# A change to a kernel

A Trainium2 kernel in raw Bass. Each change is traced through the code before it is run; then its result is given, and at the end why.

## The inputs

From the reference program:

~~~python
kernel_name = 'mk_xattn_ffn_d4_seqx_r4_e07c26'
~~~

The reference program's inputs, by name, type and shape:

~~~text
x: float32 [2, 1024, 256]
ctx_1024: float32 [2, 77, 256]
mask_BxSxS2_bk1: bool [2, 1024, 77]
mask_BxS2_bk0: bool [2, 77]
L0_xattn_Wq: float32 [16, 16, 64]
L0_xattn_bq: float32 [16, 64]
L0_xattn_Wk: float32 [16, 16, 64]
L0_xattn_bk: float32 [16, 64]
L0_xattn_Wv: float32 [16, 16, 64]
L0_xattn_bv: float32 [16, 64]
L0_xattn_Wo: float32 [256, 1024]
L0_xattn_bo: float32 [256]
L0_ffn_router_w: float32 [64, 256]
L0_ffn_w_gate: float32 [64, 256, 192]
L0_ffn_w_up: float32 [64, 256, 192]
L0_ffn_w_down: float32 [64, 192, 256]
L0_ffn_ws_gate_up: float32 [256, 384]
L0_ffn_ws_down: float32 [192, 256]
L1_xattn_Wq: float32 [256, 256]
L1_xattn_bq: float32 [256]
L1_xattn_Wk: float32 [256, 256]
L1_xattn_bk: float32 [256]
L1_xattn_Wv: float32 [256, 256]
L1_xattn_bv: float32 [256]
L1_xattn_Wo: float32 [256, 256]
L1_xattn_bo: float32 [256]
L1_ffn_wqkv: float32 [2, 256, 1536]
L1_ffn_q_scale: float32 [2, 64]
L1_ffn_k_scale: float32 [2, 64]
L1_ffn_wo: float32 [2, 512, 256]
L1_ffn_ln_g: float32 [2, 256]
L1_ffn_ln_b: float32 [2, 256]
L1_ffn_w1: float32 [2, 256, 1364]
L1_ffn_b1: float32 [2, 1364]
L1_ffn_w2: float32 [2, 682, 256]
L1_ffn_b2: float32 [2, 256]
L2_xattn_Wq: float32 [256, 256]
L2_xattn_bq: float32 [256]
L2_xattn_Wk: float32 [256, 256]
L2_xattn_bk: float32 [256]
L2_xattn_Wv: float32 [256, 256]
L2_xattn_bv: float32 [256]
L2_xattn_Wo: float32 [256, 256]
L2_xattn_bo: float32 [256]
L2_ffn_Wg: float32 [256, 8]
L2_ffn_W1: float32 [8, 256, 1024]
L2_ffn_b1: float32 [8, 1024]
L2_ffn_W2: float32 [8, 1024, 256]
L2_ffn_b2: float32 [8, 256]
L3_xattn_Wq: float32 [256, 1024]
L3_xattn_Wkv: float32 [256, 2048]
L3_xattn_Wo: float32 [1024, 256]
L3_xattn_bo: float32 [256]
L3_ffn_Wg: float32 [256, 8]
L3_ffn_bg: float32 [8]
L3_ffn_W1: float32 [8, 256, 1024]
L3_ffn_b1: float32 [8, 1024]
L3_ffn_W2: float32 [8, 1024, 256]
L3_ffn_b2: float32 [8, 256]
~~~

## The kernel

This version passes the check below. Parts that the changes do not touch are left out, as marked.

~~~python
from contextlib import ExitStack
import numpy as np
import concourse.bass as bass
from concourse import mybir
F32 = mybir.dt.float32
BF16 = mybir.dt.bfloat16
U8 = mybir.dt.uint8
U32 = mybir.dt.uint32
I32 = mybir.dt.int32
ALU = mybir.AluOpType
ACT = mybir.ActivationFunctionType
AX = mybir.AxisListType.X
P = 128
B, S, D = 2, 1024, 256
# ... lines 15 to 17 left out
DC = D // P
# ... lines 19 to 59 left out
    def bank(self, name, width=512):
# ... lines 61 to 90 left out
def load_second_weights(k, sp):
    d = k.second_inputs
    for t, n in zip(second_weights(k), ("wk", "wv", "wq", "wo", "bk", "bv", "bq", "bo")):
        sp.dma_start(t, d[n].rearrange("(c p) n -> p c n", p=P) if n in ("wk", "wv") else d[n]).then_inc(k.second_in, 16)
# ... lines 95 to 204 left out
def load_x(nc, k, block, after=None):
# ... lines 206 to 210 left out
def fourth_attention(nc, k, d):
# ... lines 212 to 218 left out
    with ExitStack() as ctx:
# ... lines 220 to 236 left out
        turned_ps, out_ps = s.bank("turned"), s.bank("out")
        score_ps = [s.bank(f"score{g}") for g in range(NG)]
        pt_ps = [s.bank(f"pt{g}") for g in range(3)]
        x_ps, logit_ps, pos_ps = turned_ps[:, 0:D], out_ps[:, D:D + E], score_ps[2][:, 448:448 + E]
# ... lines 241 to 243 left out
        maxed, exped, inverted, scaled, p_turned, p_copied, mixed, added = (
# ... lines 245 to 254 left out
        with nc.Block(no_gpsimd_drain=True) as block:
# ... lines 256 to 454 left out
            def _(act):
# ... lines 456 to 469 left out
                def copy_p(t):
                    if t >= 2:
                        act.wait_ge(mixed, t - 1)
                    for q, cs in enumerate(QUADS):
                        act.wait_ge(p_turned, 3 * t + q + 1)
                        whole_cs = [c for c in cs if PROB_CHUNKS[c][1] == P]
                        last = nc.scalar.copy(probs_t[t % 2][:, whole_cs[0]:whole_cs[-1] + 1, :], pt_ps[q][:, 0:len(whole_cs) * P].rearrange("p (c n) -> p c n", n=P))
                        for c in cs:
                            n = PROB_CHUNKS[c][1]
                            if n < P:
                                last = nc.scalar.copy(probs_t[t % 2][0:n, c, :], pt_ps[q][0:n, (c - cs[0]) * P:(c - cs[0] + 1) * P])
                        last.then_inc(p_copied, 1)
# ... lines 482 to 494 left out
            def _(pe):
# ... lines 496 to 505 left out
                def score(t, g):
# ... lines 507 to 513 left out
                    for c in range(DC):
                        last = nc.tensor.matmul(heads(score_ps[g], h0, h1), xn_t[t % 2][:, c, :], fold[:, b, h0:h1, c, :],
                                                start=c == 0, stop=c == DC - 1, skip_group_check=True)
                    last.then_inc(scored, 1)
                def turn_p(t):
                    pe.wait_ge(scaled, t + 1)
                    for q, cs in enumerate(QUADS):
                        if t >= 1:
                            pe.wait_ge(p_copied, 3 * (t - 1) + q + 1)
                        for c in cs:
                            c0, n = PROB_CHUNKS[c]
                            last = nc.tensor.transpose(pt_ps[q][0:n, (c - cs[0]) * P:(c - cs[0] + 1) * P], probs[t % 2][:, c0:c0 + n], k.ident[:, :])
                        last.then_inc(p_turned, 1)
                def mix(t):
# ... lines 528 to 536 left out
                    nc.tensor.matmul(out_ps[:, 0:D], k.ones3[:, :], c3[:, :], start=True, stop=False, skip_group_check=True)
                    for q, cs in enumerate(QUADS):
                        pe.wait_ge(p_copied, 3 * t + q + 1)
                        for c in cs:
                            n = PROB_CHUNKS[c][1]
                            last = nc.tensor.matmul(out_ps[:, 0:D], probs_t[t % 2][0:n, c, :], vw[0:n, b, c, :], start=False, stop=c == NC - 1, skip_group_check=True)
# ... lines 543 to 551 left out
                def route_x(t):
# ... lines 553 to 558 left out
                    for c in range(DC):
                        last = nc.tensor.matmul(logit_ps, rows_t[t % 2][:, c, :], ahead.wr[:, c, :], start=c == 0, stop=c == DC - 1, skip_group_check=True)
                    last.then_inc(routed, 1)
                def count(t):
# ... lines 563 to 567 left out
                    nc.tensor.matmul(pos_ps, before16[:, :], chosen[t % 2][:, :], start=True, stop=False, skip_group_check=True)
                    nc.tensor.matmul(pos_ps, k.ones[:, :], sofar[t % 3][:, :], start=False, stop=True, skip_group_check=True).then_inc(counted, 1)
# ... lines 570 to 573 left out
                nc.tensor.matmul(pos_ps, k.ones[:, :], sofar[T % 3][:, :], start=True, stop=True, skip_group_check=True).then_inc(totalled, 1)
# ... lines 575 to 581 left out
        self.zero_rows = P if tile == P else tile
M0 = Experts("m0", 64, 8, 192, 128, P, 64, ACT.Silu, 4)
M2 = Experts("m2", 8, 2, 1024, 538, 90, 48, ACT.Gelu_apprx_tanh, 8)
M3 = Experts("m3", 8, 2, 1024, None, P, 2 * T + 7, ACT.Gelu, 8)
M3.stride = B * S
M3.rows = (M3.e - 1) * B * S + 40 * P
NOWHERE = 100000.0
PAYLOAD = 288
IDS, WEIGHTS, TOKEN = slice(D, D + 8), slice(D + 8, D + 16), slice(D + 16, D + 17)
SUM_ROWS = 2560
WIDE_PAYLOAD = D + 8
SLOTS, SLOT_WEIGHTS, DROP_TO = slice(D, D + 2), slice(D + 2, D + 4), slice(D + 4, D + 5)
TOP_EPS = 1e-12
TABLE_STEPS = 17
EARLY = 3
PROB_CHUNKS = [(c, min(P, 16 * J - c)) for c in range(0, 16 * J, P)]
HEADS_OF = [(c0 // J, (c0 + n - 1) // J + 1) for c0, n in PROB_CHUNKS]
# ... lines 599 to 605 stand in the diff
    HJ = 16 * J
    ahead = k.ahead = Ahead(k, m, md)
    R = len(ahead.rows)
    with ExitStack() as ctx:
        old, old_runs = begin_stage(k)
        s = Scope(k, ctx, name)
        fold, values = s.sb("fold", [P, 16, B, J]), s.sb("values", [P, B, len(PROB_CHUNKS), WIDE])
        drop, masked = s.sb("drop", [P, T, J], U8), s.sb("masked", [P, 6 * J])
        c3, none3, bo3 = s.sb("c3", [3, 16 * B * J], BF16), s.sb("none3", [3, WIDE_OUT], BF16), s.sb("bo3", [3, D], BF16)
        wp = s.sb("wp", [P, DC, D])
        wk, bk, bks, bv = s.sb("wk", [P, DC, P]), s.sb("bk", [P, 8]), s.sb("bks", [P, 8]), s.sb("bv", [P, 8])
        wq, wv, bq = s.sb("wq", [P, 8, P]), s.sb("wv", [P, 8, P]), s.sb("bq", [P, 8, 16])
        wo, bo, kt = s.sb("wo", [P, 8, D]), s.sb("bo", [1, D]), s.sb("kt", [P, 8, B * J])
        crow, crest = s.pair("crow", [16, B * J]), s.sb("crest", [16, B * J])
        cpart = [s.sb(f"cpart{i}", [16, B * J], BF16) for i in range(3)]
        brow, brest = s.pair("brow", [1, D]), s.sb("brest", [1, D])
        bpart = [s.sb(f"bpart{i}", [1, D], BF16) for i in range(3)]
# ... lines 623 to 636 left out
        turned_ps, out_ps = s.bank("turned"), s.bank("out")
        score_ps = [s.bank(f"score{g}") for g in range(3)]
        pt_ps = [s.bank(f"pt{g}") for g in range(3)]
        k_in, q_in, values_in, mask_in, wo_in, x_in = s.sem("kin"), s.sem("qin"), s.sem("valuesin"), s.sem("maskin"), s.sem("woin"), s.sems("xin", T // 2)
        chain, kt_made, kt_copied, fold_made, fold_copied = (s.sem(n) for n in ("chain", "ktmade", "ktcopied", "foldmade", "foldcopied"))
        rows_made, rows_copied, wp_made, wp_copied, split, parts_in = (s.sem(n) for n in ("rowsmade", "rowscopied", "wpmade", "wpcopied", "split", "partsin"))
# ... lines 643 to 646 left out
        p_turned, p_copied, valued, inverted, unloaded = s.sem("pturned"), s.sem("pcopied"), s.sem("valued"), s.sem("inverted"), s.sem("unloaded")
# ... lines 648 to 657 left out
        gu_ps, shared_ps = [(score_ps[0], score_ps[1], pt_ps[0]), (pt_ps[1], pt_ps[2], out_ps)], [turned_ps, score_ps[2]]
# ... lines 659 to 661 left out
        with nc.Block(no_gpsimd_drain=True) as block:
            @block.sync
            def _(sp):
# ... lines 665 to 671 left out
                sp.dma_start(wq[:, :, :], d["wq"]).then_inc(q_in, 16)
                load_x(0)
                sp.dma_start(drop[:, :, :], d["mask"].rearrange("(t p) j -> p t j", p=P)).then_inc(mask_in, 16)
                sp.dma_start(wv[:, :, :], d["wv"]).then_inc(wo_in, 16)
                sp.dma_start(bv[:, :], d["bv"]).then_inc(wo_in, 16)
                sp.dma_start(bo[:, :], d["bo"]).then_inc(wo_in, 16)
                sp.dma_start(wo[:, :, :], d["wo"]).then_inc(wo_in, 16)
                sp.wait_ge(split, 5)
                for i in range(3):
                    sp.dma_start(parts_dram[i], cpart[i][:, :]).then_inc(parts_out, 16)
                sp.wait_ge(parts_out, 48)
                sp.dma_start(c3[:, :], parts_dram.rearrange("i h n -> i (h n)")).then_inc(parts_in, 16)
                sp.dma_start(values[:, :, :, :], d["values"]).then_inc(values_in, 16)
                load_x(1)
                ahead.load_router(sp)
                for p in range(2, T // 2):
                    load_x(p)
# ... lines 689 to 703 stand in the diff
                for i, total in enumerate(ahead.sums):
                    for c in range(0 if i else SUM_ROWS // 512 - 1, SUM_ROWS // 512):
                        sp.dma_start(total[c * 512:(c + 1) * 512, :].rearrange("(p a) d -> p (a d)", p=P), k.zeros[:, 0:4 * D]).then_inc(ahead.sum_zeroed, 16)
                for q in range(len(ahead.wgu)):
                    ahead.load_gate_up(sp, q)
                ahead.wait_scattered(sp)
                for q in range(len(ahead.xb)):
                    ahead.load_rows(sp, q)
                sp.wait_ge(ahead.sum_zeroed, 16 * 16)
                for p in range(T // 2):
                    sp.wait_ge(shared_added, p + 1)
                    sp.dma_start(ahead.sums[0][1 + 2 * p * P:1 + 2 * (p + 1) * P, :].rearrange("(t p) d -> p t d", p=P),
                                 k.x[:, 2 * p:2 * p + 2, :]).then_inc(ahead.x_stored, 16)
            @block.gpsimd
            def _(pool):
                def power_x(p):
# ... lines 720 to 735 left out
                for c in range(1, T + 2):
                    for p in STAT_PAIRS.get(c - 1, ()):
# ... lines 738 to 743 left out
            def _(dve):
# ... lines 745 to 747 left out
                    nc.vector.memset(rows[:, D:PAYLOAD], 0.0)
                dve.wait_ge(k.constants_in, 96)
                nc.vector.tensor_copy(before16[:, :], k.before[:, :])
                nc.vector.tensor_scalar(ends[:, :], k.iota[:, 0:E], -float(m.stride), NOWHERE, ALU.mult, ALU.add).then_inc(ends_made, 1)
                nc.vector.memset(sofar[0][:, :], 0.0).then_inc(rows_copied, 1)
                dve.wait_ge(rows_made, 1)
                nc.vector.tensor_copy(crow[0][:, :], out_ps[0:16, 0:B * J]).then_inc(rows_copied, 1)
                done = 0
                def then(ins):
                    nonlocal done
                    done += 1
                    ins.then_inc(split, 1)
                    dve.wait_ge(split, done)
                dve.wait_ge(rows_copied, 2)
                then(nc.vector.tensor_copy(cpart[0][:, :], crow[0][:, :]))
                then(nc.vector.tensor_tensor(crest[:, :], crow[0][:, :], cpart[0][:, :], ALU.subtract))
# ... lines 764 to 780 stand in the diff
                def aggr(t):
                    dve.wait_ge(x_stat, 3 * t + 1)
                    nc.vector.bn_aggr(k.mv[:, t, :], k.stats[:, t, :]).then_inc(x_stat, 1)
                def eps(t):
                    dve.wait_ge(x_stat, 3 * t + 2)
                    nc.vector.tensor_scalar(k.var[:, t:t + 1], k.mv[:, t, 1:2], LN_EPS, None, ALU.add).then_inc(x_stat, 1)
                def norm(t):
                    dve.wait_ge(x_powered, t // 2 + 1)
                    if t >= 2:
                        dve.wait_ge(turned, t - 1)
                    nc.vector.tensor_scalar(xn[t % 2][:, :], k.x[:, t, :], k.mv[:, t, 0:1], k.rstd[:, t:t + 1],
                                            ALU.subtract, ALU.mult).then_inc(normed, 1)
                def mask(t, g):
                    h0, h1 = HEAD_GROUPS[g]
                    if t == 0 and g == 0:
                        dve.wait_ge(mask_in, 16)
                        dve.wait_ge(chain, 1)
# ... lines 798 to 816 left out
                def add(t):
                    dve.wait_ge(y_made, t + 1)
                    nc.vector.tensor_tensor(k.x[:, t, :], k.x[:, t, :], pt_ps[2][:, D:2 * D], ALU.add).then_inc(added, 1)
# ... lines 820 to 894 left out
                def stats_pair(p):
                    for t in range(2 * p, 2 * p + 2):
                        stats(t)
                        aggr(t)
                        eps(t)
                stats_pair(0)
                norm(0)
                norm(1)
                for c in range(-1, T + 2):
                    at(c - 1, add)
                    at(c - 2, rank_sum)
                    at(c - 1, add_stats)
                    at(c - 2, rank_index)
                    at(c - 1, add_aggr)
                    at(c - 2, rank_float)
                    at(c - 1, add_eps)
                    at(c - 2, place_room)
                    at(c - 2, carry_names)
                    at(c - 2, place_pos)
                    at(c - 2, carry_total)
# ... lines 915 to 938 stand in the diff
                    at(c - 1, rank_shift)
                    at(c - 1, rank_chosen)
                def hide(c):
                    ps = gu_ps[c % 2]
                    dve.wait_ge(gated, c + 1)
                    if c >= 2:
                        dve.wait_ge(shared_y, 2 * (c - 1))
                    nc.vector.tensor_tensor(hid_rest[c % 2][:, :], gate_rest[c % 2][:, :], ps[2][0:REST, :], ALU.mult)
                    nc.vector.tensor_tensor(hid[c % 2][:, :], gate[c % 2][:, :], ps[0][:, :], ALU.mult).then_inc(hidden, 1)
                hide(0)
                hide(1)
                def add_shared(p):
                    dve.wait_ge(shared_y, p + 1)
                    xs = k.x[:, 2 * p:2 * p + 2, :].rearrange("p t d -> p (t d)")
                    nc.vector.tensor_tensor(xs, xs, shared_ps[p % 2][:, :], ALU.add).then_inc(shared_added, 1)
                for c in range(T // 4):
                    if c >= 2:
# ... lines 956 to 960 left out
            def _(act):
# ... lines 962 to 967 left out
                for h in range(16):
                    act.wait_ge(fold_made, h + 1)
                    nc.scalar.copy(fold[:, h, :, :].rearrange("p b j -> p (b j)"), pt_ps[h % 3][:, 0:B * J]).then_inc(fold_copied, 1)
                def copy_x(t):
# ... lines 972 to 974 left out
                    nc.scalar.copy(xn_t[t % 2][:, :, :], turned_ps[:, 0:D].rearrange("p (c n) -> p c n", c=DC)).then_inc(copied, 1)
# ... lines 976 to 985 left out
                def copy_p(t):
                    if t >= 2:
                        act.wait_ge(valued, t - 1)
                    for q, cs in enumerate(QUADS):
                        act.wait_ge(p_turned, 3 * t + q + 1)
                        whole = [c for c in cs if PROB_CHUNKS[c][1] == P]
                        last = nc.scalar.copy(probs_t[t % 2][:, whole[0]:whole[-1] + 1, :], pt_ps[q][:, 0:len(whole) * P].rearrange("p (c n) -> p c n", n=P))
                        for c in cs:
                            n = PROB_CHUNKS[c][1]
                            if n < P:
                                last = nc.scalar.copy(probs_t[t % 2][0:n, c, :], pt_ps[q][0:n, (c - cs[0]) * P:(c - cs[0] + 1) * P])
                        last.then_inc(p_copied, 1)
                def copy_o(t):
# ... lines 999 to 1001 left out
                    nc.scalar.copy(o_t[t % 2][:, :, :], turned_ps[:, 0:D].rearrange("p (c n) -> p c n", c=DC)).then_inc(o_copied, 1)
                def recopy(t):
                    act.wait_ge(returned, t + 1)
                    nc.scalar.copy(ahead.xn_t[:, :, t * P:(t + 1) * P], turned_ps[:, 0:D].rearrange("p (c n) -> p c n", c=DC)).then_inc(recopied, 1)
# ... lines 1006 to 1034 left out
                    gate_shared(c)
            @block.tensor
            def _(pe):
                pe.wait_ge(k.constants_in, 96)
                pe.wait_ge(k_in, 32)
                for i in range(8):
                    if i >= 3:
                        pe.wait_ge(kt_copied, i - 2)
                    r0, c = 32 * (i % 4), i // 4
                    nc.tensor.matmul(score_ps[i % 3][:, 0:B * J], wk[r0:r0 + 32, c, :], k.ctx_t[r0:r0 + 32, c, :], start=True, stop=True).then_inc(kt_made, 1)
                pe.wait_ge(kt_copied, 8)
                pe.wait_ge(q_in, 32)
                for i in range(8):
                    last = nc.tensor.matmul(out_ps[0:16, 0:B * J], bq[:, i, :], kt[:, i, :], start=i == 0, stop=i == 7)
                last.then_inc(rows_made, 1)
                for h in range(16):
                    if h >= 3:
# ... lines 1052 to 1065 stand in the diff
                    if t >= 1:
                        pe.wait_ge(copied, t)
                    if t >= 3:
                        pe.wait_ge(o_copied, t - 2)
                    for c in range(DC):
                        last = nc.tensor.transpose(turned_ps[:, c * P:(c + 1) * P], xn[t % 2][:, c * P:(c + 1) * P], k.ident[:, :])
                    last.then_inc(turned, 1)
                def score(t, g):
                    b, (h0, h1) = t // TB, HEAD_GROUPS[g]
                    if t == 0 and g == 0:
                        pe.wait_ge(fold_copied, 16)
                        pe.wait_ge(parts_in, 16)
                    if g == 0:
                        pe.wait_ge(copied, t + 1)
                    if t >= 1:
                        pe.wait_ge(exped, NG * (t - 1) + g + 1)
                    if g == 2 and t >= 3:
                        pe.wait_ge(picking, 4 * (t - 3) + 2)
                    nc.tensor.matmul(heads(score_ps[g], h0, h1), k.ones3[:, :],
                                     c3[:, :].rearrange("i (h b j) -> i h b j", h=16, b=B)[:, h0:h1, b, :], start=True, stop=False, skip_group_check=True)
                    for c in range(DC):
                        hs = [h for h in range(h0, h1) if h // 8 == c]
                        if hs:
                            last = nc.tensor.matmul(heads(score_ps[g], h0, h1)[:, hs[0] - h0:hs[-1] + 1 - h0, :], xn_t[t % 2][:, c, :],
# ... lines 1090 to 1096 stand in the diff
                        if t >= 1:
                            pe.wait_ge(p_copied, 3 * (t - 1) + q + 1)
                        if q == 2 and t >= 1:
                            pe.wait_ge(added, t)
                        for c in cs:
                            c0, n = PROB_CHUNKS[c]
                            last = nc.tensor.transpose(pt_ps[q][0:n, (c - cs[0]) * P:(c - cs[0] + 1) * P], probs[t % 2][:, c0:c0 + n], k.ident[:, :])
                        last.then_inc(p_turned, 1)
                def value(t):
                    b = t // TB
                    if t == 0:
                        pe.wait_ge(rows_copied, 3)
                        pe.wait_ge(values_in, 16)
                    if t >= 1:
                        pe.wait_ge(unloaded, t)
                    if t >= 2:
                        pe.wait_ge(logged, t - 1)
                    nc.tensor.matmul(out_ps[:, 0:WIDE_OUT], k.ones3[:, :], none3[:, :], start=True, stop=False, skip_group_check=True)
                    for q, cs in enumerate(QUADS):
                        pe.wait_ge(p_copied, 3 * t + q + 1)
                        for c in cs:
                            (c0, n), (h0, h1) = PROB_CHUNKS[c], HEADS_OF[c]
                            last = nc.tensor.matmul(out_ps[:, 17 * h0:17 * h0 + WIDE], probs_t[t % 2][0:n, c, :], values[0:n, b, c, :],
                                                    start=False, stop=True, skip_group_check=True)
                    last.then_inc(valued, 1)
                def turn_o(t):
                    pe.wait_ge(unloaded, t + 1)
                    pe.wait_ge(copied, min(t + 2, T - 1) + 1)
                    if t >= 1:
                        pe.wait_ge(recopied, t)
                    for c in range(DC):
                        last = nc.tensor.transpose(turned_ps[:, c * P:(c + 1) * P], o[t % 2][:, c * P:(c + 1) * P], k.ident[:, :])
# ... lines 1129 to 1140 stand in the diff
                def return_x(t):
                    pe.wait_ge(renormed, t + 1)
                    pe.wait_ge(o_copied, t + 1)
                    pe.wait_ge(copied, min(t + 3, T - 1) + 1)
                    for c in range(DC):
                        last = nc.tensor.transpose(turned_ps[:, c * P:(c + 1) * P], ahead.rows[t % R][:, c * P:(c + 1) * P], k.ident[:, :])
                    last.then_inc(returned, 1)
                def count(t):
                    pe.wait_ge(ranked, 3 * (t + 1))
                    if t >= 1:
                        pe.wait_ge(summed, t)
                        pe.wait_ge(picking, 4 * (t - 1) + 2)
                    pe.wait_ge(exped, NG * (min(t + 2, T - 1) + 1))
                    nc.tensor.matmul(pos_ps, before16[:, :], chosen[t % 2][:, :], start=True, stop=False, skip_group_check=True)
                    nc.tensor.matmul(pos_ps, k.ones[:, :], sofar[t % 3][:, :], start=False, stop=True, skip_group_check=True).then_inc(counted, 1)
                def route_x(t):
                    if t == 0:
# ... lines 1158 to 1160 left out
                    for c in range(DC):
                        last = nc.tensor.matmul(logit_ps, ahead.xn_t[:, c, t * P:(t + 1) * P], ahead.wr[:, c, :],
                                                start=c == 0, stop=c == DC - 1, skip_group_check=True)
# ... lines 1164 to 1172 left out
                        pe.wait_ge(hidden, c - 1)
                    for j in range(3):
                        shared_part(c, j)
                def shared_down(c):
                    pe.wait_ge(hidden, c + 1)
                    for half in range(2):
                        p = 2 * c + half
                        if p >= 2:
                            pe.wait_ge(shared_added, p - 1)
                        for j in range(2):
                            t0 = (2 * half + j) * P
                            nc.tensor.matmul(shared_ps[p % 2][:, j * D:(j + 1) * D], hid[c % 2][:, t0:t0 + P], wd[:, :], start=True, stop=False)
                            last = nc.tensor.matmul(shared_ps[p % 2][:, j * D:(j + 1) * D], hid_rest[c % 2][:, t0:t0 + P], wd_rest[:, :], start=False, stop=True)
                        last.then_inc(shared_y, 1)
                def at(t, body, *args):
                    if 0 <= t < T:
                        body(t, *args)
# ... lines 1190 to 1202 stand in the diff
                        at(c + 1, score, 2)
                    at(c, turn_o)
                    at(c - 1, route_x)
                    at(c, project)
                pe.wait_ge(shared_in, 48)
                pe.wait_ge(exped, NG * T)
                pe.wait_ge(p_copied, 3 * T)
                shared_part(0, 0)
                count(T - 2)
                shared_part(0, 1)
                shared_part(0, 2)
                return_x(T - 1)
                route_x(T - 1)
                shared_part(1, 0)
                count(T - 1)
                pe.wait_ge(added, T)
                shared_part(1, 1)
                pe.wait_ge(logged, T)
# ... lines 1221 to 1229 left out
WIDE = 96
WIDE_OUT = 17 * 14 + WIDE
HEAD_AT = [8 * (n // 2 % 2) + 2 * (n // 4) + n % 2 for n in range(16)]
QUAD_CHUNKS = [range(0, 4), range(4, 8), range(8, 10)]
class Heads:
    def __init__(self, k, d):
# ... lines 1236 to 1239 left out
        self.bq, self.bo3 = s.sb("bq", [P, DC]), s.sb("bo3", [3, D], BF16)
        self.v_dram = k.nc.dram_tensor("a2_dram_v", (J, B, D), F32, kind="Internal").ap()
        self.loaded, self.pattern_in, self.values_in = s.lasting_sems("in", 3)
        self.pieces = []
        for n in range(16):
            j = 0
            while j < J:
                c, p = divmod(n * J + j, P)
                rows = min(J - j, P - p)
                self.pieces.append((n, j, c, p, rows))
                j += rows
    def load_keys_values(self, sp, wk, wv, bk, parity, bv, sem):
        d = self.d
        sp.dma_start(wk[:, :, :], d["wk"].rearrange("(c p) n -> p c n", p=P)).then_inc(sem, 16)
        sp.dma_start(wv[:, :, :], d["wv"].rearrange("(c p) n -> p c n", p=P)).then_inc(sem, 16)
# ... lines 1255 to 1262 left out
    def place_values(self, sp):
        sp.wait_ge(self.pattern_in, 16)
        for n, j, c, p, rows in self.pieces:
            e0, head = 17 * (n - HEADS_OF[c][0]), HEAD_AT[n]
            sp.dma_start(self.values_dram[p:p + rows, :, c, e0:e0 + 16], self.v_dram[j:j + rows, :, 16 * head:16 * head + 16]).then_inc(self.values_in, 16)
def head_attention(nc, k, name, d):
# ... lines 1269 to 1275 left out
    with ExitStack() as ctx:
        old, old_runs = begin_stage(k)
        s = Scope(k, ctx, name)
        wq, wo, values = s.sb("wq", [P, DC, D]), s.sb("wo", [P, DC, D]), s.sb("values", [P, B, len(PROB_CHUNKS), WIDE])
# ... lines 1280 to 1291 left out
        turned_ps, out_ps = s.bank("turned"), s.bank("out")
        score_ps = [s.bank(f"score{g}") for g in range(NB)]
        pt_ps = [s.bank(f"pt{g}") for g in range(2)]
        x_ps, q_ps = turned_ps[:, 0:D], turned_ps[:, D:2 * D]
        y_ps, o_ps = pt_ps[1][:, D:2 * D], out_ps[:, 0:LH_OUT]
# ... lines 1297 to 1300 left out
        p_turned, p_copied, valued, inverted, unloaded = (s.sem(n) for n in ("pturned", "pcopied", "valued", "inverted", "unloaded"))
# ... lines 1302 to 1310 left out
        with nc.Block(no_gpsimd_drain=True) as block:
            @block.sync
            def _(sp):
                for n0, n1 in old_runs:
                    sp.sem_clear(range(n0, n1))
                for t, n in ((wq, "wq"), (wo, "wo")):
                    sp.dma_start(t[:, :, :], h.d[n].rearrange("(c p) n -> p c n", p=P)).then_inc(h.loaded, 16)
                sp.wait_ge(h.values_in, 16 * len(h.pieces))
# ... lines 1319 to 1465 left out
            def _(act):
# ... lines 1467 to 1486 left out
                def copy_p(t, q):
# ... lines 1488 to 1492 left out
                    last = nc.scalar.copy(probs_t[t % 2][:, whole[0]:whole[-1] + 1, :], pt_ps[q % 2][:, 0:len(whole) * P].rearrange("p (c n) -> p c n", n=P))
                    for c in cs:
                        n = PROB_CHUNKS[c][1]
                        if n < P:
                            last = nc.scalar.copy(probs_t[t % 2][0:n, c, :], pt_ps[q % 2][0:n, (c - cs[0]) * P:(c - cs[0] + 1) * P])
                    last.then_inc(p_copied, 1)
# ... lines 1499 to 1516 left out
            def _(pe):
# ... lines 1518 to 1572 left out
                def turn_p(t, q):
                    cs = QUAD_CHUNKS[q]
                    pe.wait_ge(exped, NB * t + (2 if q == 0 else 4))
                    if q == 0 and t >= 1:
                        pe.wait_ge(p_copied, 3 * t)
                    if q == 1:
                        if t >= 1:
                            pe.wait_ge(p_copied, 3 * t - 1)
                        if t >= 2:
                            pe.wait_ge(added, t - 1)
                    if q == 2:
                        pe.wait_ge(p_copied, 3 * t + 1)
                    for c in cs:
                        c0, n = PROB_CHUNKS[c]
                        last = nc.tensor.transpose(pt_ps[q % 2][0:n, (c - cs[0]) * P:(c - cs[0] + 1) * P], probs[t % 2][:, c0:c0 + n], k.ident[:, :])
                    last.then_inc(p_turned, 1)
                def value(t, q):
                    b = t // TB
                    if q == 0:
                        if t >= 1:
                            pe.wait_ge(unloaded, t)
                        nc.tensor.matmul(out_ps[:, 0:WIDE_OUT], k.ones3[:, :], none3[:, :], start=True, stop=False, skip_group_check=True)
                    pe.wait_ge(p_copied, 3 * t + q + 1)
                    for c in QUAD_CHUNKS[q]:
                        (c0, n), (h0, h1) = PROB_CHUNKS[c], HEADS_OF[c]
                        last = nc.tensor.matmul(out_ps[:, 17 * h0:17 * h0 + WIDE], probs_t[t % 2][0:n, c, :], values[0:n, b, c, :],
                                                start=False, stop=True, skip_group_check=True)
                    if q == 2:
                        last.then_inc(valued, 1)
                def project(t):
                    pe.wait_ge(o_copied, t + 1)
                    if t + 1 < T:
                        pe.wait_ge(p_copied, 3 * (t + 1) + 2)
                    if t >= 1:
                        pe.wait_ge(added, t)
                    nc.tensor.matmul(y_ps, k.ones3[:, :], h.bo3[:, :], start=True, stop=False, skip_group_check=True)
                    for c in range(DC):
                        last = nc.tensor.matmul(y_ps, o_t[t % 2][:, c, :], wo[:, c, :], start=False, stop=c == DC - 1, skip_group_check=True)
                    last.then_inc(y_made, 1)
                def route_x(t):
# ... lines 1613 to 1616 left out
                    for c in range(DC):
                        last = nc.tensor.matmul(logit_ps, rows_t[t % 2][:, c, :], ahead.wr[:, c, :], start=c == 0, stop=c == DC - 1, skip_group_check=True)
                    last.then_inc(routed, 1)
                def count(t):
# ... lines 1621 to 1625 left out
                    nc.tensor.matmul(pos_ps, before16[:, :], chosen[t % 2][:, :], start=True, stop=False, skip_group_check=True)
                    nc.tensor.matmul(pos_ps, k.ones[:, :], sofar[t % 3][:, :], start=False, stop=True, skip_group_check=True).then_inc(counted, 1)
# ... lines 1628 to 1632 left out
def second_attention(nc, k, d):
# ... lines 1634 to 1641 left out
    with ExitStack() as ctx:
# ... lines 1643 to 1655 left out
        turned_ps, out_ps, score_ps, pt_ps = (s.bank(n) for n in ("turned", "out", "score", "pt"))
# ... lines 1657 to 1661 left out
        maxed, exped, p_turned, p_copied, mixed, inverted, added = (s.sem(n) for n in ("maxed", "exped", "pturned", "pcopied", "mixed", "inverted", "added"))
# ... lines 1663 to 1673 left out
        with nc.Block(no_gpsimd_drain=True) as block:
            @block.sync
            def _(sp):
# ... lines 1677 to 1701 left out
                for t, n in ((wk3, "wk"), (wv3, "wv")):
                    sp.dma_start(t[:, :, :], d3[n].rearrange("(c p) n -> p c n", p=P)).then_inc(kv3_in, 16)
                load_x(3)
                for t, n in ((wq3, "wq"), (wo3, "wo")):
# ... lines 1706 to 1716 left out
                for i in range(3):
                    sp.dma_start(h.bo3[i:i + 1, :], hparts[i][0:1, :]).then_inc(heads_stored, 16)
# ... lines 1719 to 1825 left out
            def _(act):
                def copy_x(t):
# ... lines 1828 to 1830 left out
                    nc.scalar.copy(xn_t[t % 2][:, :, :], turned_ps[:, 0:D].rearrange("p (c n) -> p c n", c=DC)).then_inc(copied, 1)
                def copy_p(t):
# ... lines 1833 to 1835 left out
                    nc.scalar.copy(probs_t[t % 2][:, :], pt_ps[0:J, 0:P]).then_inc(p_copied, 1)
# ... lines 1837 to 1874 left out
            def _(pe):
                def turn(t):
# ... lines 1877 to 1879 left out
                    for c in range(DC):
                        last = nc.tensor.transpose(turned_ps[:, c * P:(c + 1) * P], xn[t % 2][:, c * P:(c + 1) * P], k.ident[:, :])
# ... lines 1882 to 1889 left out
                def turn_p(t):
                    pe.wait_ge(exped, t + 1)
                    if t >= 1:
                        pe.wait_ge(p_copied, t)
                    nc.tensor.transpose(pt_ps[0:J, 0:P], probs[t % 2][:, :], k.ident[:, :]).then_inc(p_turned, 1)
                def mix(t):
                    pe.wait_ge(p_copied, t + 1)
# ... lines 1897 to 1951 left out
def narrow_experts(nc, k, m, d, r):
# ... lines 1953 to 1957 left out
    with ExitStack() as ctx:
# ... lines 1959 to 1967 left out
        turned_ps, y_ps = [s.bank("turned0"), s.bank("turned1")], [s.bank("y0"), s.bank("y1")]
# ... lines 1969 to 1975 left out
        wk, wv, wq, wo, bk, bv, bq, bo = second_weights(k)
# ... lines 1977 to 1989 left out
        with nc.Block(no_gpsimd_drain=True) as block:
# ... lines 1991 to 2027 left out
            def _(pe):
                def turn(q):
# ... lines 2030 to 2033 left out
                    for c in range(DC):
                        for i in range(2):
                            o = (2 * c + i) * P
                            last = nc.tensor.transpose(turned_ps[u][:, o:o + P], xb[q % NX][:, i, c * P:(c + 1) * P], k.ident[:, :])
# ... lines 2038 to 2062 left out
                def keys_values():
                    pe.wait_ge(k.second_in, 16 * 8)
                    for i in range(DC):
                        for half, w in enumerate((wk, wv)):
# ... lines 2067 to 2070 left out
                def fold_queries():
# ... lines 2072 to 2074 left out
                    for i in range(DC):
                        nc.tensor.matmul(turned_ps[1][:, 0:B * J], bq_wide[:, i, :], kt[:, i, :], start=i == 0, stop=i == DC - 1)
                    for c in range(DC):
                        for i in range(DC):
                            last = nc.tensor.matmul(turned_ps[0][:, c * 160:c * 160 + B * J], wq[:, i, c * P:(c + 1) * P], kt[:, i, :], start=i == 0, stop=i == DC - 1)
# ... lines 2080 to 2091 left out
                def fold_values():
                    for b in range(B):
                        for i in range(DC):
                            nc.tensor.matmul(gu_ps[1][0:J, b * D:(b + 1) * D], vt[:, i, b * J:(b + 1) * J], wo[:, i, :], start=i == 0, stop=False)
# ... lines 2096 to 2110 left out
            def _(act):
                def copy_x(q):
# ... lines 2113 to 2115 left out
                    nc.scalar.copy(xt[q % 2][:, :, :, :].rearrange("p c i n -> p (c i n)"), turned_ps[q % 2][:, :]).then_inc(copied, 1)
# ... lines 2117 to 2149 left out
            def _(dve):
# ... lines 2151 to 2200 left out
                nc.vector.tensor_tensor(crow_keys[:, :, :], turned_ps[1][:, 0:B * J].rearrange("p (b j) -> p b j", b=B), factor[:, :, :], ALU.mult).then_inc(masked, 1)
                for c in range(DC):
                    nc.vector.tensor_tensor(fold[:, c, :, :], turned_ps[0][:, c * 160:c * 160 + B * J].rearrange("p (b j) -> p b j", b=B),
# ... lines 2204 to 2212 left out
def wide_experts(nc, k, m, d, r):
    ahead = r.ahead
    HC, R, N, NX, NY, NW = m.hidden // P, m.tile, m.ntiles, len(ahead.x_in), 4, len(ahead.w1_in)
    with ExitStack() as ctx:
# ... lines 2217 to 2224 left out
        turned_ps, y_ps = [s.bank("turned0"), s.bank("turned1")], [s.bank("y0"), s.bank("y1")]
# ... lines 2226 to 2232 left out
        with nc.Block(no_gpsimd_drain=True) as block:
# ... lines 2234 to 2257 left out
            def _(pe):
                pe.wait_ge(ahead.weights_in, 16 * ahead.weights_n)
                def turn(t):
# ... lines 2261 to 2263 left out
                    for c in range(DC):
                        last = nc.tensor.transpose(turned_ps[t % 2][:, c * R:(c + 1) * R], xb[t % NX][:, c * P:(c + 1) * P], k.ident[0:R, 0:R])
# ... lines 2266 to 2304 left out
            def _(dve):
                dve.wait_ge(ahead.weights_in, 16 * ahead.weights_n)
                def copy_x(t):
# ... lines 2308 to 2310 left out
                    nc.vector.tensor_copy(xt[t % 2][:, :, :], turned_ps[t % 2][:, 0:DC * R].rearrange("p (c n) -> p c n", c=DC)).then_inc(copied, 1)
# ... lines 2312 to 2334 left out
def halved_experts(nc, k, m, d, r):
    HC, R, NH, N = m.hidden // P, m.tile, 2 * m.e, HALF
    ahead = r.ahead
    with ExitStack() as ctx:
# ... lines 2339 to 2341 left out
        turned_ps, y_ps = [s.bank(f"turned{c}") for c in range(DC)], [s.bank(f"y{c}") for c in range(DC)]
# ... lines 2343 to 2351 left out
        with nc.Block(no_gpsimd_drain=True) as block:
# ... lines 2353 to 2379 left out
            def _(pe):
                pe.wait_ge(ahead.weights_in, 16 * ahead.weights_n)
                def turn(h):
                    pe.wait_ge(x_in[h % 2], 16 * (h // 2 + 1))
                    for c in range(DC):
                        if h >= 1:
                            pe.wait_ge(copied, DC * (h - 1) + c + 1)
                        for j in range(HALF_TILES):
                            last = nc.tensor.transpose(turned_ps[c][:, j * R:(j + 1) * R], xb[h % 2][:, j, c * P:(c + 1) * P], k.ident[0:R, 0:R])
# ... lines 2389 to 2430 left out
            def _(dve):
# ... lines 2432 to 2447 left out
                def copy_x(h):
                    if h >= 2:
                        dve.wait_ge(made, HC * (h - 1))
                    for c in range(DC):
                        dve.wait_ge(turned, DC * h + c + 1)
                        nc.vector.tensor_copy(xt[h % 2][:, c, :], turned_ps[c][:, 0:N]).then_inc(copied, 1)
# ... lines 2454 to 2508 left out
class Local:
    def __init__(self, k, d):
# ... lines 2511 to 2518 left out
        self.wqkv, self.wo = s.sb("wqkv", [P, DC, 3 * INNER]), s.sb("wo", [P, INNER // P, D])
# ... lines 2520 to 2529 left out
    def load_attention(self, sp, l):
        sp.dma_start(self.wqkv[:, :, :], self.d["wqkv"][l].rearrange("(c p) n -> p c n", p=P)).then_inc(self.attention_in[l], 16)
        sp.dma_start(self.wo[:, :, :], self.d["wo"][l].rearrange("(c p) n -> p c n", p=P)).then_inc(self.attention_in[l], 16)
# ... lines 2533 to 2596 left out
def local_attention(nc, k, d, l, lo, shifted_in, old_runs, forward):
    y_in, y_out = lo.y
    with ExitStack() as ctx:
        s = Scope(k, ctx, f"la{l}")
        wqkv, wo, tables = lo.wqkv, lo.wo, lo.tables
# ... lines 2602 to 2624 left out
        p_turned, p_copied = s.steps("pturned", *"0123"), s.steps("pcopied", *"0123")
# ... lines 2626 to 2632 left out
        with nc.Block(no_gpsimd_drain=True) as block:
# ... lines 2634 to 2669 left out
            def _(dve):
# ... lines 2671 to 2750 left out
                def copy_p(t, banks):
                    dve.wait_ge(mixed.sem, mixed.at(t - 1, "mixed"))
                    for j in banks:
                        dve.wait_ge(p_turned.sem, p_turned.at(t, f"{j}"))
                        nc.vector.tensor_copy(turned_probs(j), turned_bank(j)).then_inc(p_copied.sem, 1)
# ... lines 2756 to 2781 left out
            def _(act):
                for st in (copied, squared, qk_copied, v_copied, exped, p_copied, o_copied, forward.copied):
# ... lines 2784 to 2816 left out
                def copy_p(t, banks=range(4)):
                    act.wait_ge(mixed.sem, mixed.at(t - 1, "mixed"))
                    for j in banks:
                        act.wait_ge(p_turned.sem, p_turned.at(t, f"{j}"))
                        nc.scalar.copy(turned_probs(j), turned_bank(j)).then_inc(p_copied.sem, 1)
# ... lines 2822 to 2838 left out
            def _(pe):
# ... lines 2840 to 2876 left out
                def score(t):
                    u = t % 2
                    if t < LAST:
                        pe.wait_ge(p_copied.sem, p_copied.at(t - 1, "3"))
                    else:
                        pe.wait_ge(p_copied.sem, p_copied.at(t - 2, "3"))
                        pe.wait_ge(maxed.sem, maxed.at(t - 1, "max3"))
                    pe.wait_ge(qk_copied.sem, qk_copied.at(t, "k"))
                    for j0 in (0, 2):
                        for i in range(2):
                            for w, kt in enumerate((k_t[1 - u], k_t[u])):
                                for j in (j0, j0 + 1):
# ... lines 2889 to 2891 left out
                                    last = nc.tensor.matmul(score_ps[j][:, c0:c0 + P], q_t[p0:p0 + LD, hh // 2, :], kt[p0:p0 + LD, hh // 2, :],
                                                            start=True, stop=True, skip_group_check=True)
                                    if i == 1 and w == 1:
                                        last.then_inc(scored.sem, 1)
                def turn_p(t):
                    if t == LAST - 1:
                        pe.wait_ge(maxed.sem, maxed.at(LAST, "max3"))
                    if t == LAST:
                        pe.wait_ge(p_copied.sem, p_copied.at(LAST - 1, "3"))
# ... lines 2901 to 2910 left out
                def mix(t):
# ... lines 2912 to 2915 left out
                    for c in range(4):
                        if c % 2 == 0:
                            pe.wait_ge(p_copied.sem, p_copied.at(t, f"{c + 1}" if t < LAST else "3"))
                        for w in range(2):
                            for hh in (2 * c, 2 * c + 1):
                                p0 = LD * (hh % 2)
                                last = nc.tensor.matmul(c_ps[p0:p0 + LD, c * P:(c + 1) * P], v[(t - 1 + w) % 4][:, hh * LD:(hh + 1) * LD],
                                                        probs_t[:, hh, w, :], start=w == 0, stop=w == 1, skip_group_check=True)
# ... lines 2924 to 2931 left out
                def output(t):
                    pe.wait_ge(o_scaled.sem, o_scaled.at(t, "oscaled"))
                    for c in range(4):
                        last = nc.tensor.matmul(v_ps[:, 0:D], o_t[:, c, :], wo[:, c, :], start=c == 0, stop=c == 3)
# ... lines 2936 to 3115 left out
    before, here = np.where(i > j, SHUT, 0.0), np.where(i < j, SHUT, 0.0)
# ... lines 3117 to 3120 left out
def program(nc, d, out, stages=None):
    with ExitStack() as ctx:
# ... lines 3123 to 3131 left out
        k.ones3 = s.sb("ones3", [3, P], BF16)
        k.ctx_t = s.sb("ctxt", [P, DC, B * J])
        k.folded = {}
        k.iota, k.before, k.ones = s.sb("iota", [P, 64]), s.sb("before", [P, P]), s.sb("ones", [P, P])
# ... lines 3136 to 3146 left out
        with nc.Block(no_gpsimd_drain=True) as block:
# ... lines 3148 to 3156 left out
            def _(dve):
                nc.vector.memset(k.zeros[:, :], 0.0)
                nc.vector.memset(k.ones3[:, :], 1.0)
                nc.vector.memset(k.ones[:, :], 1.0)
# ... lines 3161 to 3166 left out
        k.local_inputs = d.get("local") if stages is None or "local" in stages else None
# ... lines 3168 to 3174 left out
        for name, stage in STAGES:
            if stages is None or name in stages:
                stage(nc, k, d.get(name, d))
# ... lines 3178 to 3192 left out
def per_head_weights(wq, bq, wk, bk, wv, bv, wo, bo):
# ... lines 3194 to 3196 left out
    for h in range(16):
        keys[h // 8, h % 8, :, h % 2, :] = wk[h]
        queries[h // 2, h % 2, :, h % 8, :] = wq[h].T
        values[h // 2, h % 2, :, h % 8, :] = wv[h].T
        offsets[h // 2, h % 2, :, h] = bq[h]
    return {
        "wk": keys.reshape(DC, P, P).transpose(1, 0, 2),
        "wq": queries.reshape(8, P, P).transpose(1, 0, 2), "wv": values.reshape(8, P, P).transpose(1, 0, 2),
        "bq": offsets.reshape(8, P, 16).transpose(1, 0, 2), "wo": by_slot(wo.T, 8),
# ... lines 3206 to 3217 left out
def sixteen_heads(wq, wk, wv, wo, bq, bk, bv, bo):
# ... lines 3219 to 3222 left out
    return {
        "wq": wq, "wk": wk, "wv": wv, "wo": wo.reshape(16, 16, D)[HEAD_AT].reshape(D, D),
# ... lines 3225 to 3251 left out
def lay_out(i):
    o = {
# ... lines 3254 to 3257 left out
        "before": np.triu(np.ones((P, P), np.float32), 1),
# ... lines 3259 to 3261 left out
    def att(name, n, wq, wk, wv, wo, bo):
        o[name] = {"wq": by_slot(wq.T, n), "wk": wk, "wv": wv, "wo": by_slot(wo, n), "bo": bo.reshape(1, D)}
# ... lines 3264 to 3284 left out
    lf = {n: i[f"L1_ffn_{n}"] for n in ("wqkv", "q_scale", "k_scale", "wo", "ln_g", "ln_b", "w1", "b1", "w2", "b2")}
    o["local"] = {
        **{n: lf[n] for n in ("wqkv", "wo", "w2", "b2")}, "w1": feed_forward_weights(lf["w1"]),
# ... lines 3288 to 3314 left out
~~~

## The check

Each version is built for the chip and then run in the instruction-level simulator with its race detector on. The run must end, and the outputs must be finite and agree with the reference within bounds. A version can fail by a data race, a semaphore race, a deadlock, NaN or inf, wrong values, a read of memory that it has not written, or a refusal by the build. The simulator fills memory that was never written with NaN and refuses most reads of bytes that still belong to an earlier tile.

## Change 1, to the kernel above

~~~diff
--- before.py
+++ after.py
@@ -599,7 +599,7 @@
 HEAD_GROUPS = [(0, 6), (6, 12), (12, 16)]
 QUADS = [range(0, 4), range(4, 8), range(8, 10)]
 LH_OUT = 16 * 17
-STAT_PAIRS = {0: (2, 3), 1: (4, 5, 6), 2: (7,)}
+STAT_PAIRS = {0: (2, 3), 1: (4, 5), 2: (6, 7)}
 def low_rank_attention(nc, k, name, d):
     m, md = k.experts_after[name]
     E, K = m.e, m.top
@@ -689,15 +689,13 @@
                 xbuf, zeroed, pieces, _ = k.slot_buffers[m.name]
                 def zero_slots(i):
                     sp.dma_start(xbuf[i * 4 * P:(i + 1) * 4 * P, :].rearrange("(p a) d -> p (a d)", p=P), k.zeros[:, 0:4 * PAYLOAD]).then_inc(zeroed, 16)
-                for i in range(pieces // 2):
+                for i in range(pieces):
                     zero_slots(i)
                 sp.wait_ge(split, 10)
                 for i in range(3):
                     sp.dma_start(bo_dram[i:i + 1], bpart[i][:, :]).then_inc(bo_out, 16)
                 sp.wait_ge(bo_out, 48)
                 sp.dma_start(bo3[:, :], bo_dram).then_inc(bo_in, 16)
-                for i in range(pieces // 2, pieces):
-                    zero_slots(i)
                 sp.dma_start(wgu[:, :, :], md["sgu"].rearrange("(c p) f -> p c f", p=P)).then_inc(shared_in, 16)
                 sp.dma_start(wd[:, :], md["sd"][0:P]).then_inc(shared_in, 16)
                 sp.dma_start(wd_rest[:, :], md["sd"][P:F]).then_inc(shared_in, 16)
@@ -764,17 +762,19 @@
                 then(nc.vector.tensor_copy(cpart[1][:, :], crest[:, :]))
                 then(nc.vector.tensor_tensor(crow[1][:, :], crest[:, :], cpart[1][:, :], ALU.subtract))
                 then(nc.vector.tensor_copy(cpart[2][:, :], crow[1][:, :]))
-                def split_bo():
+                def copy_output_row():
                     dve.wait_ge(rows_made, 2)
                     nc.vector.tensor_tensor(brow[0][:, :], bo[:, :], out_ps[0:1, D:2 * D], ALU.add).then_inc(rows_copied, 1)
+                def copy_output_fold():
+                    dve.wait_ge(wp_made, 1)
+                    nc.vector.tensor_copy(wp[:, :, :].rearrange("p c d -> p (c d)"), pt_ps[0][:, :]).then_inc(wp_copied, 1)
+                def split_bo():
                     dve.wait_ge(rows_copied, 3)
                     then(nc.vector.tensor_copy(bpart[0][:, :], brow[0][:, :]))
                     then(nc.vector.tensor_tensor(brest[:, :], brow[0][:, :], bpart[0][:, :], ALU.subtract))
                     then(nc.vector.tensor_copy(bpart[1][:, :], brest[:, :]))
                     then(nc.vector.tensor_tensor(brow[1][:, :], brest[:, :], bpart[1][:, :], ALU.subtract))
                     then(nc.vector.tensor_copy(bpart[2][:, :], brow[1][:, :]))
-                    dve.wait_ge(wp_made, 1)
-                    nc.vector.tensor_copy(wp[:, :, :].rearrange("p c d -> p (c d)"), pt_ps[1][:, :]).then_inc(wp_copied, 1)
                 def stats(t):
                     dve.wait_ge(x_in[t // 2], 16)
                     nc.vector.bn_stats(k.stats[:, t, :], k.x[:, t, :]).then_inc(x_stat, 1)
@@ -915,24 +915,28 @@
                     at(c - 2, place_slot)
                     at(c - 2, carry_weights)
                     at(c - 2, place)
+                    for p in STAT_PAIRS.get(c, ()):
+                        stats_pair(p)
                     at(c + 1, mask, 0)
                     at(c + 1, maximum, 0)
+                    if c == 0:
+                        copy_output_row()
+                        copy_output_fold()
                     at(c + 1, mask, 1)
                     at(c - 1, renorm)
                     at(c + 1, maximum, 1)
                     if c == -1:
                         mask(0, 2)
                         maximum(0, 2)
-                        split_bo()
                         stats_pair(1)
                     at(c + 3, norm)
-                    for p in STAT_PAIRS.get(c, ()):
-                        stats_pair(p)
                     at(c, invert)
                     at(c, unload)
                     if c >= 0:
                         at(c + 1, mask, 2)
                         at(c + 1, maximum, 2)
+                    if c == 0:
+                        split_bo()
                     at(c - 1, log)
                     at(c - 1, rank_top)
                     at(c - 1, rank_left)
@@ -1052,14 +1056,16 @@
                         pe.wait_ge(fold_copied, h - 2)
                     r0 = 64 * (h % 2)
                     nc.tensor.matmul(pt_ps[h % 3][:, 0:B * J], wq[r0:r0 + 64, h // 2, :], kt[r0:r0 + 64, h // 2, :], start=True, stop=True).then_inc(fold_made, 1)
-                def outputs():
+                def output_row():
                     pe.wait_ge(wo_in, 64)
                     pe.wait_ge(rows_copied, 2)
                     for i in range(8):
                         last = nc.tensor.matmul(out_ps[0:1, D:2 * D], bv[:, i:i + 1], wo[:, i, :], start=i == 0, stop=i == 7)
                     last.then_inc(rows_made, 1)
+                def output_fold():
+                    pe.wait_ge(p_copied, 1)
                     for i in range(8):
-                        last = nc.tensor.matmul(pt_ps[1][:, i // 4 * D:(i // 4 + 1) * D], wv[:, i, :], wo[:, i, :], start=i % 4 == 0, stop=i % 4 == 3)
+                        last = nc.tensor.matmul(pt_ps[0][:, i // 4 * D:(i // 4 + 1) * D], wv[:, i, :], wo[:, i, :], start=i % 4 == 0, stop=i % 4 == 3)
                     last.then_inc(wp_made, 1)
                 def turn(t):
                     pe.wait_ge(normed, t + 1)
@@ -1090,7 +1096,7 @@
                                                     fold[:, hs[0]:hs[-1] + 1, b, :], start=False, stop=True, skip_group_check=True)
                     last.then_inc(scored, 1)
                 def turn_p(t):
-                    if t == 0:
+                    if t == 1:
                         pe.wait_ge(wp_copied, 1)
                     for q, cs in enumerate(QUADS):
                         pe.wait_ge(exped, NG * t + (2 if q == 0 else 3))
@@ -1129,12 +1135,17 @@
                     last.then_inc(o_turned, 1)
                 def project(t):
                     if t == 0:
+                        pe.wait_ge(wp_copied, 1)
+                    if t == 2:
                         pe.wait_ge(bo_in, 16)
                     pe.wait_ge(o_copied, t + 1)
                     pe.wait_ge(p_copied, 3 * t + 3)
                     if t >= 1:
                         pe.wait_ge(added, t)
-                    nc.tensor.matmul(pt_ps[2][:, D:2 * D], k.ones3[:, :], bo3[:, :], start=True, stop=False)
+                    if t < 2:
+                        nc.tensor.matmul(pt_ps[2][:, D:2 * D], k.ones[0:1, :], brow[0][:, :], start=True, stop=False)
+                    else:
+                        nc.tensor.matmul(pt_ps[2][:, D:2 * D], k.ones3[:, :], bo3[:, :], start=True, stop=False)
                     for c in range(DC):
                         last = nc.tensor.matmul(pt_ps[2][:, D:2 * D], o_t[t % 2][:, c, :], wp[:, c, :], start=False, stop=c == DC - 1)
                     last.then_inc(y_made, 1)
@@ -1190,13 +1201,16 @@
                 turn(0)
                 for c in range(-1, T):
                     at(c, turn_p)
+                    if c == 0:
+                        output_row()
                     at(c + 2, turn)
                     at(c - 2, count)
                     at(c + 1, score, 0)
+                    if c == 0:
+                        output_fold()
                     at(c + 1, score, 1)
                     if c == -1:
                         score(0, 2)
-                        outputs()
                     at(c, value)
                     at(c - 1, return_x)
                     if c >= 0:
~~~

### Trace

1. The diff, hunk by hunk.
   - `STAT_PAIRS`: pair 6 moves from key 1 to key 2. This touches DVE `stats_pair`, Pool `power_x`, `x_stat` and `x_powered`.
   - SP: all `zero_slots(i)` now precede `sp.wait_ge(split, 10)`.
   - DVE bodies: the old `split_bo` becomes `copy_output_row` (`out_ps` to `brow[0]`), `copy_output_fold` (`pt_ps[0]`, formerly `pt_ps[1]`, to `wp`) and `split_bo` (the five splits).
   - DVE loop: at c=0 the two copies run after `maximum(1, 0)` and `split_bo` after `maximum(1, 2)`. The statistics pairs move ahead of the masks.
   - PE bodies: `outputs` becomes `output_row` and `output_fold`, the latter waiting on `p_copied` 1.
   - `turn_p`: the wait on `wp_copied` moves from t=0 to t=1.
   - `project`: `wp_copied` at t=0 and `bo_in` at t=2. Tiles 0 and 1 take the bias from `k.ones[0:1, :]` and `brow[0]`.
   - PE loop: `output_row` after `turn_p(0)`, `output_fold` after `score(1, 0)`.

2. `STAT_PAIRS`. S=1024, B=2 and P=128 give T=16 tiles and 8 pairs. DVE does pairs 0 and 1 early, then 2,3 at c=0, 4,5 at c=1 and 6,7 at c=2. Tile order is unchanged, so `dve.wait_ge(x_stat, 3 * t + 1)` and `3 * t + 2` still see the preceding increments.
   Does `norm` ever ask too early? `at(c + 3, norm)` reaches tile 4 at c=1, tile 8 at c=5 and tile 12 at c=9. Pool uses key c-1, so pairs 2,3 come at its c=1 and 6,7 at its c=3. The statistics for tile 12 are issued seven DVE trips before `norm(12)`. The rest of the Pool loop is left out, but the printed order leaves ample lead.

3. Statistics ahead of the masks. At c=0 DVE runs `stats_pair(2)` and `stats_pair(3)`, waiting on `x_in[2]` and `x_in[3]`. SP issues `load_x(2)` to `load_x(7)` before any zeroing and before `sp.wait_ge(split, 10)`; its earlier `split` 5 comes from DVE's opening splits. Nothing printed there needs a mask of c=0.

4. SP. `zeroed` keeps the same total of increments, and the printed zeroing lines contain no wait. Could `sp.wait_ge(split, 10)` form a cycle, now that the splits run late in c=0? DVE reaches them after `unload(0)`, which needs `value(0)`. PE's inputs for that are `wo_in`, `parts_in`, `values_in` and x tiles, all issued earlier by SP. The shared weights and later SP loads are first waited on after PE's main loop (`shared_in`, 48). No cycle arises there.

5. `output_row` and its copy. PE waits `wo_in` 64 and `rows_copied` 2, so the `crow` read of `out_ps` is finished. It writes `out_ps[0:1, 256:512]`, then `rows_made` reaches 2.
   DVE reads the row and raises `rows_copied` to 3. `value(0)` overwrites columns 0 to 333 (WIDE_OUT = 17*14+96 = 334), which overlap the row; its `pe.wait_ge(rows_copied, 3)` at t=0 closes that. Between them PE writes the turned, score and `pt_ps[0]` banks only. The bank clear by `start=True` meets no open group, because `value(0)` opens its own later.
   DVE's read of `bo` is covered because `rows_made` 2 follows PE's wait on all four `wo_in` loads.

6. `output_fold` reuses `pt_ps[0]`. `turn_p(0)` put four transposes there, and ACT `copy_p(0)` reads them with one copy for q=0 that raises `p_copied` to 1. `pe.wait_ge(p_copied, 1)` therefore orders the overwrite after that read.
   ACT may still be reading `pt_ps[1]` and `pt_ps[2]`, which are other banks. The eight matmuls form two sequential groups, columns 0 to 255 and 256 to 511. The second start clears bits, not data, as the Trainium skill's PSUM page says, so the first half stands. Its loads were covered by `output_row`'s wait on `wo_in`.
   DVE waits `wp_made` 1, reads all 512 columns and raises `wp_copied`. The next writer is `turn_p(1)`, which begins with `if t == 1: pe.wait_ge(wp_copied, 1)`. Write, read and rewrite are ordered.

7. The removed wait at `turn_p(0)`. What else did it protect? The old fold occupied `pt_ps[1]`, no longer used by it. Earlier `pt_ps` readers were the 16 fold copies on ACT, and `score(0, 0)` waits `fold_copied` 16 before `turn_p(0)`. The read of `wp` by `project(0)` has its own wait now. Closed.

8. Deadlock around c=0. PE runs `turn_p(0)`, `output_row`, `turn(2)`, `score(1, 0)`, `output_fold`, `score(1, 1)`, `value(0)`. DVE runs `mask(1, 0)`, `maximum(1, 0)`, the two copies, then `mask(1, 1)`.
   `turn(2)` needs `norm(2)`, issued by DVE at c=-1, and `copied` 2. `score(1, 0)` needs `exped` 1. Neither needs a DVE copy of c=0. DVE's `mask(1, 0)` needs only `score(1, 0)`, ahead of the fold on PE. The fold then needs ACT's first quad copy.
   If ACT performs `copy_x(2)` or the exponential of (1, 0) before that copy, both inputs are already produced: `turn(2)` and `maximum(1, 0)` precede the blocking points. Only an ACT order with the exponential of (1, 1) before `copy_p(0)` would close a cycle. ACT's loop is left out, so that order is not decided by printed lines and no cycle is shown.

9. `project`. For t=0 and t=1 the new operands are `k.ones[0:1, :]`, shape [1,128], and `brow[0]`, shape [1,256], both on partition 0. `k.ones` is already a stationary operand beside `sofar`; its memset is in the opening program block.
   `brow[0]` is written before `rows_copied` reaches 3, which PE saw in `value(0)`, earlier in its queue than `project(0)`. Does `split_bo` overwrite it meanwhile? It writes `bpart`, `brest` and `brow[1]` only, so both sides just read. The output is [128,256] in `pt_ps[2][:, D:2 * D]`, and contracting one row adds bo + bv·wo to every token. That is the value which the three bf16 parts reconstruct.

10. Tiles 2 to 15 use `bo3`, guarded once by `if t == 2: pe.wait_ge(bo_in, 16)`. Its sources come after `split` 10: the five initial plus five later `then` calls, with `done` shared. `dve.wait_ge(rows_copied, 3)` precedes the first late split. SP waits `bo_out` 48 before reading `bo_dram` back. DVE reaches these splits at c=0, well before PE's `project(2)`, and they do not depend on it.

11. Weighing. No uncovered access appears. The riskiest new access is the fold's overwrite of `pt_ps[0]` between two tiles' transposes. `pe.wait_ge(p_copied, 1)` closes it on one side and `turn_p(1)`'s wait on `wp_copied` on the other. The remaining doubt is the unprinted ACT order behind `p_copied`, a possible hang but not a shown one. The forecast is a pass.

Verdict before the run: it passes the check (chance of passing: 85 in 100).

### Result

The version passed the check. It also gave the right result on a Trainium2 chip.

## Why change 1 passed

A near version failed with a data race:

~~~text
PsumBankConflict: PSUM bank conflict (core 0): Activation READ(a0_turned_bank) and the earlier PE WRITE(a0_turned_bank) both use PSUM bank 0, partitions 0-31, and nothing orders them: the earlier instruction is PE instruction #69 and engine Activation is only synchronized with PE instructions through #63.
Prior Instruction I-2765 :  PE Matmult out=[dt.float32@a0_turned_bank_set+256:[[512, 128], [1, 256]]] in=[dt.float32@a0_wo_set+768:[[2048, 128], [1, 256]], dt.float32@a0_wv_set+384:[[1024, 128], [1, 128]]] start_tensor_calc=False stop_tensor_calc=True tile_size=(128, 128) tile_position=(0, 0)  update:S[a0_wpmade]++1
[cut]
~~~

From that version to this one (the hunks that bear on the fault; 3 others are left out):

~~~diff
--- before.py
+++ after.py
@@ -766,7 +766,7 @@
                     dve.wait_ge(rows_made, 2)
                     nc.vector.tensor_tensor(brow[0][:, :], bo[:, :], out_ps[0:1, D:2 * D], ALU.add).then_inc(rows_copied, 1)
-                def copy_output_fold(c):
-                    dve.wait_ge(wp_made, c + 1)
-                    nc.vector.tensor_copy(wp[:, c, :], turned_ps[:, D:2 * D]).then_inc(wp_copied, 1)
+                def copy_output_fold():
+                    dve.wait_ge(wp_made, 1)
+                    nc.vector.tensor_copy(wp[:, :, :].rearrange("p c d -> p (c d)"), pt_ps[0][:, :]).then_inc(wp_copied, 1)
                 def split_bo():
                     dve.wait_ge(rows_copied, 3)
@@ -1065,10 +1063,8 @@
                         last = nc.tensor.matmul(out_ps[0:1, D:2 * D], bv[:, i:i + 1], wo[:, i, :], start=i == 0, stop=i == 7)
                     last.then_inc(rows_made, 1)
-                def output_fold(c):
-                    pe.wait_ge(wo_in, 64)
-                    if c:
-                        pe.wait_ge(wp_copied, c)
-                    for i in range(4 * c, 4 * c + 4):
-                        last = nc.tensor.matmul(turned_ps[:, D:2 * D], wv[:, i, :], wo[:, i, :], start=i % 4 == 0, stop=i % 4 == 3, skip_group_check=True)
+                def output_fold():
+                    pe.wait_ge(p_copied, 1)
+                    for i in range(8):
+                        last = nc.tensor.matmul(pt_ps[0][:, i // 4 * D:(i // 4 + 1) * D], wv[:, i, :], wo[:, i, :], start=i % 4 == 0, stop=i % 4 == 3)
                     last.then_inc(wp_made, 1)
                 def turn(t):
@@ -1101,4 +1097,6 @@
                     last.then_inc(scored, 1)
                 def turn_p(t):
+                    if t == 1:
+                        pe.wait_ge(wp_copied, 1)
                     for q, cs in enumerate(QUADS):
                         pe.wait_ge(exped, NG * t + (2 if q == 0 else 3))
@@ -1210,11 +1208,9 @@
                     at(c + 1, score, 0)
                     if c == 0:
-                        output_fold(0)
+                        output_fold()
                     at(c + 1, score, 1)
                     if c == -1:
                         score(0, 2)
                     at(c, value)
-                    if c == 0:
-                        output_fold(1)
                     at(c - 1, return_x)
                     if c >= 0:
~~~

The easiest place to break is the borrowed PSUM bank of the output fold. `output_fold` writes `pt_ps[0]`, which ACT reads in `copy_p(0)`. `pe.wait_ge(p_copied, 1)` puts the fold after that read. DVE's copy follows `wp_made`, and `turn_p(1)` may refill the bank only after `pe.wait_ge(wp_copied, 1)`. ACT's next read of the bank needs that refill's `p_turned`.

The near version folded into `turned_ps[:, D:2 * D]`, the other half of the bank from which ACT copies `turned_ps[:, 0:D]`. It waited on `wo_in`, and on `wp_copied` for the second half, never on ACT's copy.

The blamed write reads `wo` at +768 = 3·256 and `wv` at +384 = 3·128, so it is i=3, the last matmul of `output_fold(0)`. Two matmuls of `score(1, 0)` and four of the fold make six, and 69 − 6 = 63. So PE #63 is likely the last transpose of `turn(2)`, and the ACT read is likely `copy_x(2)`; the message does not name them so.

The deciding rule, from the message and the Trainium skill's PSUM page: two engines must be ordered per bank and quadrant, even at disjoint columns.

The trace in hindsight. Step 6 decided it: both sides of the fold in `pt_ps[0]` are closed by printed waits.

Step 8 has one false claim: "Only an ACT order with the exponential of (1, 1) before `copy_p(0)` would close a cycle". The exponential of (1, 2) placed there would close one too, since `score(1, 2)` stands behind `output_fold` on PE and `maximum(1, 2)` behind `copy_output_fold` on DVE.

Step 8 also rests on the left-out ACT loop and part of `mask`, step 4 on the left-out body of `unload`, and step 2 on part of the Pool loop. The pass settles the open doubt of step 8 for the simulator, and the chip run finished with the right result.

To carry over. When a change borrows part of a PSUM bank for another matmul group, check the wait against every other engine's access to that whole bank, before the write and after the copy out, not just against the same columns.
